# A change to a kernel

A Trainium2 kernel in raw Bass. Each change is traced through the code before it is run; then its result is given, and at the end why.

## The inputs

From the reference program:

~~~python
kernel_name = 'mk_cond_resid_d2_seqx_r2_b13ec0'
~~~

The reference program's inputs, by name, type and shape:

~~~text
x: float32 [8, 1024, 512]
cond_512: float32 [8, 256]
L0_cond_weight: float32 [512, 512]
L0_cond_bias: float32 [512]
L0_cond_affine_w: float32 [512, 256]
L0_cond_affine_b: float32 [512]
L1_cond_k_aff_w: float32 [512, 256]
L1_cond_k_aff_b: float32 [512]
L1_cond_k_w: float32 [512, 512]
L1_cond_k_b: float32 [512]
L1_cond_o_aff_w: float32 [512, 256]
L1_cond_o_aff_b: float32 [512]
L1_cond_o_w: float32 [512, 512]
L1_cond_o_b: float32 [512]
~~~

## The kernel

This version passes the check below. Parts that the changes do not touch are left out, as marked.

~~~python
from contextlib import ExitStack
import concourse.bass as bass
from concourse import mybir
F32 = mybir.dt.float32
F32R = mybir.dt.float32r
ALU = mybir.AluOpType
ACT = mybir.ActivationFunctionType
AX_X = mybir.AxisListType.X
P = 128
HEADS = 16
EPS = 1e-8
CLAMP = 256.0
DMA = 16
def build(nc, xT, condT, wT, affT, aff_b, lin_b, block_ones, token_mask, head_diag, dim_eye, outT):
    F, NT = xT.shape
    SD, B = condT.shape
    HD = F // HEADS
    KB = F // P
    SB = SD // P
    HR = P // HD
    T = 256
    N = NT // T
    PER_BATCH = NT // B // T
    R = P // HD
    TB = T // R
    TG = P // HEADS
    NG = T // TG
    QS = 8
    CT = 4
    PB = 512 // P
    NPB = QS // PB
    DEPTH = 4
    NX1 = DEPTH + 2
    FIRST_LOOP = DEPTH + 2
    NLB = 4
    GAIN = (float(SD) ** -0.5, 1.0, 1.0)
    SCALE = float(HD) ** -0.5
    WARM_END = 14
    WARM_STYLES, WARM_L0 = 9, 24
    POOL_GROUPS = 3
    L0, K, O = range(3)
    assert HR == R == CT == 4 and TG == 8 and NG == 32 and TB == 2 * CT * QS
    xT_v = xT.rearrange("(k p) t -> p k t", p=P)
    outT_v = outT.rearrange("(k p) t -> p k t", p=P)
    with ExitStack() as ctx:
        def sb(name, shape, dt=F32):
            return ctx.enter_context(nc.sbuf_tensor(name, [P] + shape, dt))
        def ps(name, shape):
            return ctx.enter_context(nc.psum_tensor(name, [P] + shape, F32))
        def sem(name):
            return ctx.enter_context(nc.semaphore(name))
# ... lines 52 to 65 left out
        x_sb = sb("x", [2, KB, T])
# ... lines 67 to 71 left out
        k_rhs = sb("k_rhs", [TB, HEADS])
# ... lines 73 to 79 left out
        p_turned = sb("p_turned", [NG, HEADS])
# ... lines 81 to 85 left out
        k_dram = nc.dram_tensor("k_turned", (2, F, T), F32).ap()
        v_dram = nc.dram_tensor("v_turned", (2, P, TB * HEADS), F32).ap()
        y_dram = nc.dram_tensor("y_turned", (2, F, T), F32).ap()
        def halves(t, a, b, n=2):
            names = [f"d{d}" for d in range(len(t.shape) - 1)]
            flat = t.rearrange(f"p {' '.join(names)} -> p ({' '.join(names)})")
            return [flat[:, h * a * b:(h + 1) * a * b].rearrange("p (a b) -> p a b", a=a) for h in range(n)]
# ... lines 93 to 95 left out
        parts = (KB, 2, 2)
        lin_ps = ps("lin_ps", [NLB, 512])
        s_ps = ps("s_ps", [2, 512])
        y_ps = ps("y_ps", [NPB, 512])
        ld_w = [[sem(f"ld_w{l}_{h}") for h in range(parts[l])] for l in range(3)]
        ld_cond, ld_small = sem("ld_cond"), sem("ld_small")
        ld_aff = [sem(f"ld_aff{l}") for l in range(3)]
        ld_x = [sem(f"ld_x{i}") for i in range(2)]
        v_out_landed, v_in_landed = sem("v_out_landed"), sem("v_in_landed")
        k_out_landed, k_in_landed = sem("k_out_landed"), sem("k_in_landed")
        y_out_landed, y_in_landed = sem("y_out_landed"), sem("y_in_landed")
        y_last_landed = [sem(f"y_last_landed{h}") for h in range(2)]
        st_o = [sem(f"st_o{i}") for i in range(2)]
        g_eps, g_pad, g_warm, g_zero = sem("g_eps"), sem("g_pad"), sem("g_warm"), sem("g_zero")
        g_kbd, a_kbd = sem("g_kbd"), sem("a_kbd")
# ... lines 111 to 115 left out
        pe_lin, a_lin = sem("pe_lin"), sem("a_lin")
# ... lines 117 to 120 left out
        pe_s, a_even, v_sc = sem("pe_s"), sem("a_even"), sem("v_sc")
        v_max, v_sub, a_exp = sem("v_max"), sem("v_sub"), sem("a_exp")
        v_sum, v_rcp, v_prob, v_pt = sem("v_sum"), sem("v_rcp"), sem("v_prob"), sem("v_pt")
# ... lines 124 to 126 left out
        v_out = sem("v_out")
        def blocks(l, c, ms=range(KB)):
            return [("lin", l, c, m) for m in ms]
        def one(step, c):
            return [(step, c)]
        def split_done(l, h):
            return sum(parts[:l]) + h + 1
        last = N - 1
        def pe_steps(i):
            return blocks(L0, i) + blocks(O, i - 4) + blocks(K, i) + one("pv", i - 2) + one("scores", i - 1)
        pe_program = (
            [("warm", WARM_STYLES)] + one("styles", L0) + [("warm", WARM_L0)] + blocks(L0, 0, [0, 1]) + one("norms", L0)
            + blocks(L0, 0, [2]) + one("styles", K) + blocks(L0, 0, [3]) + blocks(L0, 1) + one("norms", K)
            + blocks(K, 0) + one("styles", O) + blocks(L0, 2) + blocks(K, 1) + one("norms", O) + blocks(L0, 3)
            + one("scores", 0)
            + blocks(K, 2) + blocks(L0, 4) + one("scores", 1) + one("pv", 0)
            + blocks(K, 3) + blocks(L0, 5) + one("scores", 2) + one("pv", 1)
            + blocks(K, 4) + blocks(O, 0) + one("scores", 3) + one("pv", 2)
            + blocks(K, 5) + blocks(O, 1) + one("scores", 4) + one("pv", 3))
        pe_program += [step for i in range(FIRST_LOOP, last - 1) for step in pe_steps(i)]
        pe_program += (
            blocks(L0, last - 1) + blocks(O, last - 5, [0, 1, 2]) + blocks(K, last - 1) + blocks(L0, last)
            + one("pv", last - 3) + one("scores", last - 2) + blocks(K, last)
            + one("scores", last - 1) + blocks(O, last - 5, [3]) + blocks(O, last - 4, [0]) + one("pv", last - 2)
            + blocks(O, last - 4, [1, 2, 3]) + blocks(O, last - 3, [0, 1]) + one("scores", last)
            + one("pv", last - 1) + blocks(O, last - 3, [2, 3]) + blocks(O, last - 2, [0, 1])
            + one("pv", last) + blocks(O, last - 2, [2, 3]) + blocks(O, last - 1) + [("warm", WARM_END)]
            + blocks(O, last))
        block_no = {}
        for step in pe_program:
            if step[0] == "lin":
                block_no[step[1:]] = len(block_no)
        def done(l, c, m):
            return block_no[(l, c, m)] + 1
        block = ctx.enter_context(nc.Block())
        @block.sync
        def _(sp):
            def load_x(c):
                if c >= 2:
                    sp.wait_ge(v_x1, 2 * (c - 1))
                sp.dma_start(x_sb[:, c % 2], xT_v[:, :, c * T:(c + 1) * T]).then_inc(ld_x[c % 2], DMA)
            def load_affine(l):
                sp.dma_start(aff_v[l], affT[l].rearrange("(s p) f -> p s f", p=P)).then_inc(ld_aff[l], DMA)
            def load_affine_bias(l):
                sp.dma_start(affb_sb[l][:], aff_b[l]).then_inc(ld_aff[l], DMA)
            def load_weights(l, h):
                ks = slice(h * KB // parts[l], (h + 1) * KB // parts[l])
                sp.dma_start(w_raw[l][:, ks], wT[l].rearrange("(k p) f -> p k f", p=P)[:, ks]).then_inc(
                    ld_w[l][h], DMA)
            def k_to_dram(c):
                sp.wait_ge(a_lin, done(K, c, KB - 1))
                if c >= 2:
                    sp.wait_ge(k_in_landed, DMA * HR * (c - 1))
                sp.dma_start(k_dram[c % 2].rearrange("(k p) t -> p k t", p=P), kx_sb[:, c % 2]).then_inc(
                    k_out_landed, DMA)
            def k_from_dram(c):
                sp.wait_ge(k_out_landed, DMA * (c + 1))
                if c:
                    sp.wait_ge(v_krhs, c)
                for r in range(R):
                    t0 = (r % 2 * 2 + r // 2) * TB
                    sp.dma_start(k_st[HD * r:HD * (r + 1)],
                                 k_dram[c % 2].rearrange("(n d) t -> d n t", d=HD)[:, :, t0:t0 + TB]
                                 ).then_inc(k_in_landed, DMA)
            def v_to_dram(c):
                sp.wait_ge(v_krhs, c + 1)
                if c >= 2:
                    sp.wait_ge(v_in_landed, DMA * CT * (c - 1))
                sp.dma_start(v_dram[c % 2], k_rhs[:, :, :].rearrange("p w n -> p (w n)")).then_inc(v_out_landed, DMA)
            def v_from_dram(c):
                sp.wait_ge(v_out_landed, DMA * (c + 1))
                if c:
                    sp.wait_ge(v_v, c)
                src = v_dram[c % 2].rearrange("(r d) (c s) -> d r c s", d=HD, c=CT)
                for ct in range(CT):
                    sp.dma_start(k_v[HD * ct:HD * (ct + 1)].rearrange("p r x n -> p r (x n)"),
                                 src[:, :, ct]).then_inc(v_in_landed, DMA)
            def y_to_dram(c, js=range(HR)):
                sp.wait_ge(a_y, 2 * (c + 1))
                if c >= 2:
                    sp.wait_ge(y_in_landed, DMA * (c - 1))
                for j in js:
                    sp.dma_start(y_dram[c % 2].rearrange("(n d) t -> d n t", d=HD)[:, :, j * TB:(j + 1) * TB],
                                 y_sb[HD * j:HD * (j + 1), :, :, :].rearrange("p n l s -> p n (l s)")
                                 ).then_inc(y_out_landed, DMA)
            def y_from_dram(c, parts=1):
                sp.wait_ge(y_out_landed, DMA * HR * (c + 1))
                if c:
                    sp.wait_ge(a_yhi, 2 * c)
                    sp.wait_ge(v_ylo, 2 * c)
                for h in range(parts):
                    ks = slice(h * KB // parts, (h + 1) * KB // parts)
                    sp.dma_start(yr_sb[:, ks], y_dram[c % 2].rearrange("(k p) t -> p k t", p=P)[:, ks]).then_inc(
                        y_last_landed[h] if parts > 1 else y_in_landed, DMA)
            def store(c, h, parts):
                ks = slice(h * KB // parts, (h + 1) * KB // parts)
                sp.wait_ge(v_out, 2 * c + 2 * (h + 1) // parts)
                sp.dma_start(outT_v[:, ks, c * T:(c + 1) * T], o_sb[:, c % 2, ks]).then_inc(st_o[c % 2], DMA)
            load_affine(L0)
            sp.dma_start(cond_sb[:, :, 0:B], condT.rearrange("(s p) b -> p s b", p=P)).then_inc(ld_cond, DMA)
            load_affine_bias(L0)
            load_x(0)
            for h in range(parts[L0]):
                load_weights(L0, h)
            load_x(1)
            for l in range(3):
                sp.dma_start(bias_sb[l][:], lin_b[l]).then_inc(ld_small, DMA)
            sp.dma_start(tok_mask[:], token_mask).then_inc(ld_small, DMA)
            for l in (K, O):
                load_affine(l)
                load_affine_bias(l)
                for h in range(parts[l]):
                    load_weights(l, h)
            load_x(2)
            load_x(3)
            k_to_dram(0)
            k_from_dram(0)
            load_x(4)
            v_to_dram(0)
            k_to_dram(1)
            k_from_dram(1)
            v_from_dram(0)
            load_x(5)
            v_to_dram(1)
            k_to_dram(2)
            k_from_dram(2)
# ... lines 253 to 280 left out
            k_to_dram(last - 2)
            k_from_dram(last - 2)
            v_from_dram(last - 3)
            y_to_dram(last - 4)
            store(last - 6, 0, 1)
            y_from_dram(last - 4)
            v_to_dram(last - 2)
            k_to_dram(last - 1)
            k_from_dram(last - 1)
            v_from_dram(last - 2)
            y_to_dram(last - 3)
            v_to_dram(last - 1)
            y_from_dram(last - 3)
            k_to_dram(last)
            k_from_dram(last)
            v_from_dram(last - 1)
            store(last - 5, 0, 1)
            y_to_dram(last - 2)
            v_to_dram(last)
            y_from_dram(last - 2)
# ... lines 301 to 311 left out
            for b in range(2):
                sp.wait_ge(st_o[b], DMA * (len(range(b, N, 2)) + (b == last % 2)))
        @block.gpsimd
        def _(pool):
            pool.memset(p_turned[:, 0:TG, :], 0.0).then_inc(g_warm, 1)
            pool.memset(cond_sb[:, :, B:HD], 0.0).then_inc(g_pad, 1)
            for l in range(3):
                pool.memset(style_sq[l][:, :, B:HD], 0.0).then_inc(g_pad, 1)
            pool.memset(eps_sb[:, :], EPS).then_inc(g_eps, 1)
            pool.memset(k_bd[:, :, :, :], 0.0).then_inc(g_zero, 1)
            def spread_k(c):
                pool.wait_ge(v_krhs, c + 1)
                for r in range(POOL_GROUPS):
                    pool.tensor_copy(k_bd[HD * r:HD * (r + 1), r], k_rhs[HD * r:HD * (r + 1)]).then_inc(g_kbd, 1)
            pool.wait_ge(g_zero, 1)
            for c in range(N):
                spread_k(c)
        @block.tensor
        def _(pe):
            operands = {L0: (x_hi, x_lo), K: (x1_hi, x1_lo)}
            split = {L0: (a_xhi, v_xlo), K: (a_x1hi, v_x1lo), O: (a_yhi, v_ylo)}
            def linear(l, c, m):
                n = block_no[(l, c, m)]
                if n >= NLB:
                    pe.wait_ge(a_lin, n - NLB + 1)
                borrowed = l == O or (l, c) == (L0, 1)
                hi, lo = (y_hi[:, c % 2], y_lo[:, c % 2]) if borrowed else operands[l]
                passes = [(k, w, r) for k in range(KB)
                          for w, r in ((w_hi[l], hi), (w_hi[l], lo), (w_lo[l], hi))]
                for q, (k, w, r) in enumerate(passes):
                    if m == 0 and q in (0, len(passes) // 2):
                        h = int(q > 0)
                        pe.wait_ge(split[l][0], 2 * c + h + 1)
                        pe.wait_ge(split[l][1], 2 * c + h + 1)
                    if m == 0 and c == 0 and q % (len(passes) // parts[l]) == 0:
                        h = q * parts[l] // len(passes)
                        pe.wait_ge(a_whi, split_done(l, h))
                        pe.wait_ge(v_wlo, split_done(l, h))
                    mm = pe.matmul(lin_ps[:, n % NLB, 0:T], w[:, k, m * P:(m + 1) * P], r[:, k, :],
                                   start=(q == 0), stop=(q == len(passes) - 1))
                mm.then_inc(pe_lin, 1)
            def warm(n):
                pe.wait_ge(g_warm, 1)
                idle = p_turned[:, 0:TG, :].rearrange("p g h -> p (g h)")
                for _ in range(n):
                    pe.matmul(s_ps[:, 0, 0:P], idle, idle, start=True, stop=True)
            def columns_turned(t, k):
                return t[:, k].rearrange("p (m j i) -> p j m i", j=4, i=HD)
            def styles(l):
                pe.wait_ge(ld_aff[l], DMA * 2)
                if l == 0:
                    pe.wait_ge(ld_cond, DMA)
                    pe.wait_ge(g_pad, 1)
                for s in range(SB):
                    for j in range(4):
                        mm = pe.matmul(y_ps[HD * j:HD * (j + 1), 0, l * P:(l + 1) * P], cond_sb[:, s, :],
                                       columns_turned(aff_v[l], s)[:, j], start=(s == 0), stop=(s == SB - 1))
                mm.then_inc(pe_style, 1)
            def norms(l):
                pe.wait_ge(v_ssq, l + 1)
                pe.wait_ge(a_wsq, l + 1)
                pe.wait_ge(g_pad, l + 2)
                for k in range(KB):
                    for j in range(4):
                        mm = pe.matmul(y_ps[HD * j:HD * (j + 1), 1, l * P:(l + 1) * P], style_sq[l][:, k, :],
                                       columns_turned(w_sq[l], k)[:, j], start=(k == 0), stop=(k == KB - 1))
                mm.then_inc(pe_norm, 1)
            def scores(c):
                pe.wait_ge(g_kbd, POOL_GROUPS * (c + 1))
                pe.wait_ge(a_kbd, (R - POOL_GROUPS) * (c + 1))
                if c:
                    pe.wait_ge(v_sc, c)
                for x in range(2):
                    for q in range(QS // 2):
                        for ct in range(CT):
                            w = (ct * 2 + x) * QS + 2 * q
                            mm = pe.matmul(s_ps[HD * ct:HD * (ct + 1), x, q * P:(q + 1) * P],
                                           k_rhs[:, w:w + 2].rearrange("p w n -> p (w n)"),
                                           k_bd[:, :, w:w + 2].rearrange("p r w n -> p r (w n)"),
                                           start=True, stop=True)
                mm.then_inc(pe_s, 1)
            def pv(c):
                pe.wait_ge(v_pbd, c + 1)
                pe.wait_ge(a_pbd, TG // 2 * (c + 1))
                pe.wait_ge(v_v, c + 1)
                if c == 0:
                    pe.wait_ge(a_norm, 3)
                else:
                    pe.wait_ge(a_y, 2 * c)
                for q in range(QS):
                    for j in range(4):
                        hi, x = j // 2, j % 2
                        grp = ((x * QS // 2 + q // 2) * 2 + hi) * 2 + q % 2
                        mm = pe.matmul(y_ps[HD * j:HD * (j + 1), q // PB, (q % PB) * P:(q % PB + 1) * P],
                                       v_sb[:, c % 2, j * QS + q],
                                       p_bd[:, grp].rearrange("p t h -> p (t h)"), start=True, stop=True)
                mm.then_inc(pe_pv, 1)
            stages = {"warm": warm, "lin": linear, "styles": styles, "norms": norms, "scores": scores, "pv": pv}
            for stage, *args in pe_program:
                stages[stage](*args)
        @block.scalar
        def _(act):
            evacuated = []
            def evacuate(l, c, m, out):
                evacuated.append((l, c, m))
                assert done(l, c, m) == len(evacuated)
                act.wait_ge(pe_lin, done(l, c, m))
                b = c // PER_BATCH
                if c == 0 and m == 0:
# ... lines 421 to 426 left out
            def hi_part(l, c, h, out, src, raised):
                b = c // PER_BATCH
                if c == 0:
                    act.wait_ge(v_style, l + 1)
                for k in range(h * KB // 2, (h + 1) * KB // 2):
                    a = act.activation(out[:, k], src[:, k], ACT.Copy, scale=style[l][:, k, b:b + 1])
                a.then_inc(raised, 1)
            def x_hi_of(c, h):
                act.wait_ge(ld_x[c % 2], DMA * (c // 2 + 1))
                if c >= 2:
                    act.wait_ge(pe_lin, done(L0, c - 1 if c > 2 else 0, KB - 1))
                hi_part(L0, c, h, y_hi[:, 1] if c == 1 else x_hi, x_sb[:, c % 2], a_xhi)
            def weights_hi(l, h):
                ks = slice(h * KB // parts[l], (h + 1) * KB // parts[l])
                act.wait_ge(ld_w[l][h], DMA)
                act.activation(w_hi[l][:, ks], w_raw[l][:, ks], ACT.Copy).then_inc(a_whi, 1)
            def weights_squared(l):
                act.activation(w_sq[l], w_raw[l], ACT.Square).then_inc(a_wsq, 1)
            def roots(l):
                act.wait_ge(pe_norm, l + 1)
                act.activation(norm[l][:].rearrange("p m b -> p (m b)"), y_ps[:, 1, l * P:(l + 1) * P], ACT.Sqrt,
                               bias=eps_sb[:, 0:1]).then_inc(a_norm, 1)
                if l == O:
                    act.preload_act_table_set("natural_log_exp_and_others")
# ... lines 451 to 463 left out
            def x1_hi_of(c, h):
                if c and h == 0:
                    act.wait_ge(pe_lin, done(K, c - 1, KB - 1))
                act.wait_ge(v_x1, 2 * c + h + 1)
                hi_part(K, c, h, x1_hi, x1_sb[:, c % NX1], a_x1hi)
            def y_hi_of(c, h):
                if c == last:
                    act.wait_ge(y_last_landed[h], DMA)
                else:
                    act.wait_ge(y_in_landed, DMA * (c + 1))
                if c >= 2:
                    act.wait_ge(pe_lin, done(O, c - 2, KB - 1))
                hi_part(O, c, h, y_hi[:, c % 2], yr_sb, a_yhi)
            def even_scores(c):
                if c == 0:
                    act.wait_ge(v_wlo, split_done(O, 1))
                    act.wait_ge(v_odd, 1)
                else:
                    act.wait_ge(v_pt, c)
                act.wait_ge(pe_s, c + 1)
                act.activation(sc[:], s_ps[:, :, :].rearrange("p x (g o n) -> p (x g) o n", o=2, n=HEADS)[:, :, 0],
                               ACT.Copy, scale=odd_mask[:, 0:1]).then_inc(a_even, 1)
            def evacuate_y(c, l):
                if c and l == 0:
                    act.wait_ge(y_out_landed, DMA * HR * c)
                act.wait_ge(pe_pv, c + 1)
                act.activation(y_sb[:, :, l].rearrange("p h (c q) -> p h c q", c=CT),
                               y_ps[:, :, :].rearrange("p b (q c l h) -> p l h c (b q)", c=CT, l=2, h=HEADS)[:, l],
                               ACT.Copy).then_inc(a_y, 1)
            def results_to_dram(c):
                act.wait_ge(a_y, 2 * (c + 1))
                act.wait_ge(y_in_landed, DMA * (c - 1))
                for j in range(HR // 2, HR):
                    act.dma_start(y_dram[c % 2].rearrange("(n d) t -> d n t", d=HD)[:, :, j * TB:(j + 1) * TB],
                                  y_sb[HD * j:HD * (j + 1), :, :, :].rearrange("p n l s -> p n (l s)")
                                  ).then_inc(y_out_landed, DMA)
            def exponentials(c):
                act.wait_ge(v_sub, c + 1)
                act.activation(sc[:], sc[:], ACT.Exp, scale=SCALE).then_inc(a_exp, 1)
            def spread_some(c, t):
                act.wait_ge(v_pt, c + 1)
                act.wait_ge(pe_pv, c)
                act.activation(p_bd[:, :, TG // 2 + t, :], p_turned[:], ACT.Copy,
                               scale=tok_mask[:, TG // 2 + t:TG // 2 + t + 1]).then_inc(a_pbd, 1)
            def copy_keys(c):
                if c == 0:
                    act.wait_ge(g_zero, 1)
                act.wait_ge(v_krhs, c + 1)
                for r in range(POOL_GROUPS, R):
                    act.activation(k_bd[HD * r:HD * (r + 1), r], k_rhs[HD * r:HD * (r + 1)], ACT.Copy).then_inc(a_kbd, 1)
            def l0_out(c, m):
                if m == 0 and c >= NX1:
                    act.wait_ge(v_out, 2 * (c - NX1 + 1))
                evacuate(L0, c, m, x1_sb[:, c % NX1, m])
            def k_out(c, m):
                if m == 0 and c >= 2:
                    act.wait_ge(k_out_landed, DMA * (c - 1))
                evacuate(K, c, m, kx_sb[:, c % 2, m])
            def o_out(c, m):
                if m == 0 and c >= 2:
                    act.wait_ge(st_o[c % 2], DMA * (c // 2))
                evacuate(O, c, m, o_sb[:, c % 2, m].rearrange("p (l j s) -> p j l s", l=2, j=4))
            def act_steps(i):
                c0, c1, c2, c3, c4 = range(i, i - 5, -1)
                return [
                    (c2, even_scores), (c0, l0_out, 0), (c2, exponentials), (c0, l0_out, 1), (c0, l0_out, 2),
                    (c0, x1_hi_of, 0), (c0, l0_out, 3), (c4, o_out, 0), (c0, x1_hi_of, 1), (c2, spread_some, 0),
                    (c4, o_out, 1), (c2, spread_some, 1), (i + 1, x_hi_of, 0), (c4, o_out, 2), (c2, spread_some, 2),
                    (i + 1, x_hi_of, 1), (c4, o_out, 3), (c2, spread_some, 3), (c1, copy_keys), (c0, k_out, 0),
                    (c3, y_hi_of, 0), (c0, k_out, 1), (c3, y_hi_of, 1), (c0, k_out, 2), (c0, k_out, 3),
                    (c2, evacuate_y, 0), (c2, evacuate_y, 1)]
            act_head = [
                (0, l0_out, 0), (0, l0_out, 1), (K, weights_hi, 0), (0, l0_out, 2), (0, x1_hi_of, 0), (0, l0_out, 3),
                (K, weights_hi, 1), (0, x1_hi_of, 1), (K, weights_squared), (1, l0_out, 0), (1, l0_out, 1),
                (1, l0_out, 2), (1, l0_out, 3), (K, roots), (2, x_hi_of, 0), (2, x_hi_of, 1), (0, k_out, 0),
                (0, k_out, 1), (0, k_out, 2), (0, k_out, 3), (O, weights_hi, 0), (2, l0_out, 0), (1, x1_hi_of, 0),
                (2, l0_out, 1), (1, x1_hi_of, 1), (2, l0_out, 2), (O, weights_hi, 1), (2, l0_out, 3),
                (O, weights_squared), (3, x_hi_of, 0), (1, k_out, 0), (3, x_hi_of, 1), (1, k_out, 1), (1, k_out, 2),
                (1, k_out, 3), (O, roots), (2, x1_hi_of, 0), (2, x1_hi_of, 1), (0, copy_keys), (3, l0_out, 0),
                (3, l0_out, 1), (3, l0_out, 2), (3, l0_out, 3), (4, x_hi_of, 0), (4, x_hi_of, 1), (0, even_scores),
                (1, copy_keys), (2, k_out, 0), (0, exponentials), (2, k_out, 1), (2, k_out, 2), (2, k_out, 3),
                (3, x1_hi_of, 0), (3, x1_hi_of, 1), (0, spread_some, 0), (4, l0_out, 0), (0, spread_some, 1),
                (0, spread_some, 2), (4, l0_out, 1), (0, spread_some, 3), (4, l0_out, 2), (4, l0_out, 3),
                (5, x_hi_of, 0), (5, x_hi_of, 1), (1, even_scores), (0, evacuate_y, 0), (0, evacuate_y, 1),
                (3, k_out, 0), (1, exponentials), (2, copy_keys), (3, k_out, 1), (3, k_out, 2), (3, k_out, 3),
                (1, spread_some, 0), (4, x1_hi_of, 0), (1, spread_some, 1), (5, l0_out, 0), (4, x1_hi_of, 1),
                (1, spread_some, 2), (5, l0_out, 1), (1, spread_some, 3), (5, l0_out, 2), (5, l0_out, 3),
# ... lines 551 to 559 left out
            act_tail = [
# ... lines 561 to 564 left out
                (last - 3, spread_some, 2), (last - 3, spread_some, 3), (last - 1, k_out, 0), (last - 1, k_out, 1),
                (last - 1, k_out, 2), (last - 1, k_out, 3), (last - 2, copy_keys), (last, l0_out, 0),
                (last - 4, y_hi_of, 0), (last, l0_out, 1), (last - 4, y_hi_of, 1), (last, l0_out, 2),
                (last, x1_hi_of, 0), (last, l0_out, 3), (last, x1_hi_of, 1), (last - 3, evacuate_y, 0),
                (last - 3, evacuate_y, 1), (last - 2, even_scores), (last, k_out, 0), (last - 1, copy_keys),
                (last - 2, exponentials), (last, k_out, 1), (last, k_out, 2), (last, k_out, 3),
                (last - 1, even_scores), (last - 2, spread_some, 0), (last - 3, y_hi_of, 0),
                (last - 2, spread_some, 1), (last - 3, y_hi_of, 1), (last - 2, spread_some, 2),
                (last - 2, spread_some, 3), (last - 5, o_out, 3), (last - 1, exponentials), (last - 4, o_out, 0),
                (last - 2, evacuate_y, 0), (last - 2, evacuate_y, 1), (last, copy_keys), (last - 4, o_out, 1),
                (last - 4, o_out, 2), (last - 1, spread_some, 0), (last - 1, spread_some, 1), (last - 4, o_out, 3),
                (last - 1, spread_some, 2), (last - 1, spread_some, 3), (last - 3, o_out, 0), (last - 3, o_out, 1),
                (last, even_scores), (last - 1, evacuate_y, 0), (last - 1, evacuate_y, 1), (last, exponentials),
                (last - 2, y_hi_of, 0), (last - 2, y_hi_of, 1), (last - 3, o_out, 2), (last - 3, o_out, 3),
                (last - 2, o_out, 0), (last, spread_some, 0), (last, spread_some, 1), (last, spread_some, 2),
                (last, spread_some, 3), (last - 2, o_out, 1), (last, evacuate_y, 0), (last, evacuate_y, 1),
                (last, results_to_dram), (last - 1, y_hi_of, 0), (last - 1, y_hi_of, 1), (last - 2, o_out, 2),
                (last - 2, o_out, 3), (last - 1, o_out, 0), (last - 1, o_out, 1), (last, y_hi_of, 0),
                (last - 1, o_out, 2), (last, y_hi_of, 1), (last - 1, o_out, 3), (last, o_out, 0), (last, o_out, 1),
                (last, o_out, 2), (last, o_out, 3)]
            for c, step, *args in act_head + [s for i in range(FIRST_LOOP, last - 1) for s in act_steps(i)] + act_tail:
                step(c, *args)
        @block.vector
        def _(dve):
            def lo_part(l, c, h, out, src, hi, made, raised):
                b = c // PER_BATCH
                dve.wait_ge(made, 2 * c + h + 1)
                for k in range(h * KB // 2, (h + 1) * KB // 2):
                    v = dve.scalar_tensor_tensor(out=out[:, k], in0=src[:, k], scalar=style[l][:, k, b:b + 1],
                                                 in1=hi[:, k], op0=ALU.mult, op1=ALU.subtract)
                v.then_inc(raised, 1)
            def x_lo_of(c, h):
                hi, lo = (y_hi[:, 1], y_lo[:, 1]) if c == 1 else (x_hi, x_lo)
                lo_part(L0, c, h, lo, x_sb[:, c % 2], hi, a_xhi, v_xlo)
            def x1_lo_of(c, h):
                lo_part(K, c, h, x1_lo, x1_sb[:, c % NX1], x1_hi, a_x1hi, v_x1lo)
            def y_lo_of(c, h):
                lo_part(O, c, h, y_lo[:, c % 2], yr_sb, y_hi[:, c % 2], a_yhi, v_ylo)
            def style_of(l):
                dve.wait_ge(pe_style, l + 1)
                dve.transpose(style_t[:].rearrange("p m b -> p (m b)"), y_ps[:, 0, l * P:(l + 1) * P]).then_inc(v_stt, 1)
                dve.wait_ge(v_stt, l + 1)
                dve.scalar_tensor_tensor(
                    out=style[l][:], in0=style_t[:, :, 0:B], scalar=GAIN[l],
                    in1=affb_sb[l][:].unsqueeze(2).to_broadcast([P, KB, B]),
                    op0=ALU.mult, op1=ALU.add).then_inc(v_style, 1)
                dve.wait_ge(v_style, l + 1)
                dve.tensor_tensor(style_sq[l][:, :, 0:B], style[l][:], style[l][:], ALU.mult).then_inc(v_ssq, 1)
            def weights_lo(l, h):
                ks = slice(h * KB // parts[l], (h + 1) * KB // parts[l])
                dve.wait_ge(a_whi, split_done(l, h))
                dve.tensor_tensor(w_lo[l][:, ks], w_raw[l][:, ks], w_hi[l][:, ks], ALU.subtract).then_inc(v_wlo, 1)
            def demod_of(l):
                dve.wait_ge(a_norm, l + 1)
                dve.transpose(norm_t[:].rearrange("p m b -> p (m b)"),
                              norm[l][:].rearrange("p m b -> p (m b)")).then_inc(v_nt, 1)
                dve.wait_ge(v_nt, l + 1)
                dve.reciprocal(demod[l][:], norm_t[:, :, 0:B]).then_inc(v_demod, 1)
# ... lines 623 to 635 left out
            def turn_k(c):
                dve.wait_ge(k_in_landed, DMA * R * (c + 1))
                if c:
                    dve.wait_ge(pe_s, c)
                    dve.wait_ge(v_out_landed, DMA * c)
                dve.tensor_copy(k_rhs[:].rearrange("p (c x q) n -> p c x q n", c=CT, x=2),
                                k_st[:].rearrange("p n (x c q) -> p c x q n", x=2, c=CT)).then_inc(v_krhs, 1)
# ... lines 643 to 653 left out
            def make_x1(c, h):
                x1h = x1_sb[:, c % NX1, h * half:(h + 1) * half]
                dve.wait_ge(a_lin, done(L0, c, (h + 1) * half - 1))
                dve.tensor_scalar(x1h, x1h, CLAMP, -CLAMP, ALU.min, ALU.max).then_inc(v_clip, 1)
                dve.wait_ge(v_clip, 2 * c + h + 1)
                dve.tensor_tensor(x1h, x1h, x_sb[:, c % 2, h * half:(h + 1) * half], ALU.add).then_inc(v_x1, 1)
            def merge_scores(c):
                dve.wait_ge(a_even, c + 1)
                odd = s_ps[:, :, :].rearrange("p x (g o n) -> p (x g) o n", o=2, n=HEADS)[:, :, 1]
                dve.scalar_tensor_tensor(out=sc[:], in0=odd, scalar=odd_mask[:, 1:2], in1=sc[:],
                                         op0=ALU.mult, op1=ALU.add).then_inc(v_sc, 1)
            def subtract_maxima(c):
                dve.wait_ge(v_sc, c + 1)
                dve.tensor_reduce(out=mx[:], in_=sc[:], axis=AX_X, op=ALU.max).then_inc(v_max, 1)
                dve.wait_ge(v_max, c + 1)
                dve.tensor_tensor(sc[:], sc[:], mx[:].unsqueeze(2).to_broadcast([P, NG, HEADS]),
                                  ALU.subtract).then_inc(v_sub, 1)
            def finish(c, h):
                oh = o_sb[:, c % 2, h * half:(h + 1) * half]
                dve.wait_ge(a_lin, done(O, c, (h + 1) * half - 1))
                dve.tensor_tensor(oh, oh, x1_sb[:, c % NX1, h * half:(h + 1) * half], ALU.add).then_inc(v_out, 1)
            half = KB // 2
            def sums(c):
                dve.wait_ge(a_exp, c + 1)
                dve.tensor_reduce(out=total[:], in_=sc[:], axis=AX_X, op=ALU.add).then_inc(v_sum, 1)
                dve.wait_ge(v_sum, c + 1)
                dve.reciprocal(rcp[:], total[:]).then_inc(v_rcp, 1)
            def normalise(c):
                dve.wait_ge(v_rcp, c + 1)
                dve.tensor_tensor(sc[:], sc[:], rcp[:].unsqueeze(2).to_broadcast([P, NG, HEADS]),
                                  ALU.mult).then_inc(v_prob, 1)
                if c:
                    dve.wait_ge(a_pbd, TG // 2 * c)
                    dve.wait_ge(v_pbd, c)
                dve.wait_ge(v_prob, c + 1)
                dve.transpose(p_turned[:].rearrange("p g h -> p (g h)"),
                              sc[:].rearrange("p g h -> p (g h)")).then_inc(v_pt, 1)
            def spread_probabilities(c):
                dve.wait_ge(v_pt, c + 1)
                dve.wait_ge(pe_pv, c)
                for t in range(TG // 2):
                    v = dve.tensor_scalar(p_bd[:, :, t, :], p_turned[:], tok_mask[:, t:t + 1], None, ALU.mult)
                v.then_inc(v_pbd, 1)
            def dve_steps(i):
                c0, c1, c2, c3, c4 = range(i, i - 5, -1)
                return [
                    (c2, merge_scores), (c2, subtract_maxima), (c0, make_x1, 0), (c2, sums), (c2, normalise),
                    (c0, make_x1, 1), (c0, x1_lo_of, 0), (c0, x1_lo_of, 1), (c2, spread_probabilities), (c1, turn_k),
                    (c2, turn_v), (i + 1, x_lo_of, 0), (i + 1, x_lo_of, 1), (c4, finish, 0), (c4, finish, 1),
                    (c3, y_lo_of, 0), (c3, y_lo_of, 1)]
            dve_head = [
                (K, style_of), (0, make_x1, 0), (K, weights_lo, 0), (0, make_x1, 1), (0, x1_lo_of, 0),
                (K, weights_lo, 1), (0, x1_lo_of, 1), (1, make_x1, 0), (K, demod_of), (1, make_x1, 1),
                (2, x_lo_of, 0), (2, x_lo_of, 1), (O, style_of), (1, x1_lo_of, 0), (1, x1_lo_of, 1), (2, make_x1, 0),
                (O, weights_lo, 0), (2, make_x1, 1), (3, x_lo_of, 0), (3, x_lo_of, 1), (0, turn_k),
                (O, weights_lo, 1), (2, x1_lo_of, 0), (2, x1_lo_of, 1), (O, demod_of), (3, make_x1, 0),
                (3, make_x1, 1), (4, x_lo_of, 0), (4, x_lo_of, 1), (1, turn_k), (0, merge_scores),
                (0, subtract_maxima), (0, sums), (0, normalise), (0, turn_v), (0, spread_probabilities),
                (3, x1_lo_of, 0), (3, x1_lo_of, 1), (4, make_x1, 0), (4, make_x1, 1), (1, merge_scores),
                (1, subtract_maxima), (5, x_lo_of, 0), (5, x_lo_of, 1), (2, turn_k), (1, sums), (1, normalise),
                (1, turn_v), (1, spread_probabilities), (4, x1_lo_of, 0), (4, x1_lo_of, 1), (5, make_x1, 0),
                (5, make_x1, 1), (0, y_lo_of, 0), (0, y_lo_of, 1), (2, merge_scores), (2, subtract_maxima),
                (3, turn_k), (2, sums), (2, normalise), (2, turn_v), (2, spread_probabilities), (5, x1_lo_of, 0),
                (5, x1_lo_of, 1), (6, x_lo_of, 0), (6, x_lo_of, 1), (0, finish, 0), (0, finish, 1), (3, merge_scores),
                (3, subtract_maxima), (3, sums), (1, y_lo_of, 0), (1, y_lo_of, 1), (3, normalise), (4, turn_k),
                (3, turn_v), (3, spread_probabilities), (1, finish, 0), (1, finish, 1), (2, y_lo_of, 0),
                (2, y_lo_of, 1)]
            dve_tail = [
                (last - 3, merge_scores), (last - 3, subtract_maxima), (last - 1, make_x1, 0), (last - 3, sums),
                (last - 1, make_x1, 1), (last - 1, x1_lo_of, 0), (last - 1, x1_lo_of, 1), (last - 3, normalise),
                (last - 3, spread_probabilities), (last, x_lo_of, 0), (last, x_lo_of, 1), (last - 2, turn_k),
                (last - 3, turn_v), (last, make_x1, 0), (last - 4, y_lo_of, 0), (last - 4, y_lo_of, 1),
                (last - 5, finish, 0), (last, make_x1, 1), (last, x1_lo_of, 0), (last, x1_lo_of, 1),
                (last - 2, merge_scores), (last - 1, turn_k), (last - 2, subtract_maxima), (last - 2, sums),
                (last - 2, normalise), (last - 2, spread_probabilities), (last - 2, turn_v), (last - 1, merge_scores),
                (last - 1, subtract_maxima), (last - 5, finish, 1), (last - 3, y_lo_of, 0), (last - 3, y_lo_of, 1),
                (last - 1, sums), (last, turn_k), (last - 1, normalise), (last - 1, spread_probabilities),
                (last - 1, turn_v), (last - 4, finish, 0), (last - 4, finish, 1), (last, merge_scores),
                (last, subtract_maxima), (last, sums), (last - 2, y_lo_of, 0), (last, normalise),
                (last - 2, y_lo_of, 1), (last, spread_probabilities), (last, turn_v), (last - 3, finish, 0),
                (last - 3, finish, 1), (last - 2, finish, 0), (last - 1, y_lo_of, 0), (last - 1, y_lo_of, 1),
                (last - 2, finish, 1), (last - 1, finish, 0), (last, y_lo_of, 0), (last, y_lo_of, 1),
                (last - 1, finish, 1), (last, finish, 0), (last, finish, 1)]
            for c, step, *args in dve_head + [s for i in range(FIRST_LOOP, last - 1) for s in dve_steps(i)] + dve_tail:
                step(c, *args)
SMALL = 3 + 1
_LAYERS = (("L0_cond_weight", "L0_cond_affine_w", "L0_cond_affine_b", "L0_cond_bias"),
           ("L1_cond_k_w", "L1_cond_k_aff_w", "L1_cond_k_aff_b", "L1_cond_k_b"),
           ("L1_cond_o_w", "L1_cond_o_aff_w", "L1_cond_o_aff_b", "L1_cond_o_b"))
def kernel(**inputs):
# ... lines 744 to 747 left out
    B, L, F = x.shape
# ... lines 749 to 755 left out
    HD = F // HEADS
# ... lines 757 to 761 left out
    d = {n: nc.dram_tensor(n, a.shape, mybir.dt.from_np(a.dtype), kind="ExternalInput").ap() for n, a in arrays.items()}
    outT = nc.dram_tensor("outT", (F, B * L), F32, kind="ExternalOutput").ap()
# ... lines 764 to 769 left out
~~~

## The check

Each version is built for the chip and then run in the instruction-level simulator with its race detector on. The run must end, and the outputs must be finite and agree with the reference within bounds. A version can fail by a data race, a semaphore race, a deadlock, NaN or inf, wrong values, a read of memory that it has not written, or a refusal by the build. The simulator fills memory that was never written with NaN and refuses most reads of bytes that still belong to an earlier tile. The race detector takes semaphore waits and drains, with what follows from them, as order. Queue order serves between TensorE's matmuls and transposes, except in the row-tile case below; on another engine it does not order a compute instruction's write after an earlier compute instruction's read, whatever the distance. It also counts as data races, when nothing orders them, two engines on one PSUM bank and 32-partition quadrant, reads included; two matmuls from different row tiles of one tiling mode into one bank and quadrant; and two Pool instructions in which different Q7 cores both read or both write the same 16 partitions, the cores being counted from each operand's start partition. A wait on an engine's compute instruction covers its earlier compute instructions. Most reads of SBUF or PSUM bytes last written under another tensor's name are refused, padding included.

## Change 1, to the kernel above

~~~diff
--- before.py
+++ after.py
@@ -35,8 +35,8 @@
     NLB = 4
     GAIN = (float(SD) ** -0.5, 1.0, 1.0)
     SCALE = float(HD) ** -0.5
-    WARM_END = 14
-    WARM_STYLES, WARM_L0 = 9, 24
+    WARM_PV, WARM_END = 14, 6
+    WARM_STYLES, WARM_L0 = 9, 19
     POOL_GROUPS = 3
     L0, K, O = range(3)
     assert HR == R == CT == 4 and TG == 8 and NG == 32 and TB == 2 * CT * QS
@@ -101,6 +101,7 @@
         ld_cond, ld_small = sem("ld_cond"), sem("ld_small")
         ld_aff = [sem(f"ld_aff{l}") for l in range(3)]
         ld_x = [sem(f"ld_x{i}") for i in range(2)]
+        ld_x0 = [sem(f"ld_x0_{h}") for h in range(2)]
         v_out_landed, v_in_landed = sem("v_out_landed"), sem("v_in_landed")
         k_out_landed, k_in_landed = sem("k_out_landed"), sem("k_in_landed")
         y_out_landed, y_in_landed = sem("y_out_landed"), sem("y_in_landed")
@@ -135,7 +136,7 @@
         def pe_steps(i):
             return blocks(L0, i) + blocks(O, i - 4) + blocks(K, i) + one("pv", i - 2) + one("scores", i - 1)
         pe_program = (
-            [("warm", WARM_STYLES)] + one("styles", L0) + [("warm", WARM_L0)] + blocks(L0, 0, [0, 1]) + one("norms", L0)
+            [("warm", WARM_STYLES)] + one("styles", L0) + [("warm", WARM_L0)] + [("lin", L0, 0, 0, 2)] + one("norms", L0)
             + blocks(L0, 0, [2]) + one("styles", K) + blocks(L0, 0, [3]) + blocks(L0, 1) + one("norms", K)
             + blocks(K, 0) + one("styles", O) + blocks(L0, 2) + blocks(K, 1) + one("norms", O) + blocks(L0, 3)
             + one("scores", 0)
@@ -149,18 +150,23 @@
             + one("pv", last - 3) + one("scores", last - 2) + blocks(K, last)
             + one("scores", last - 1) + blocks(O, last - 5, [3]) + blocks(O, last - 4, [0]) + one("pv", last - 2)
             + blocks(O, last - 4, [1, 2, 3]) + blocks(O, last - 3, [0, 1]) + one("scores", last)
-            + one("pv", last - 1) + blocks(O, last - 3, [2, 3]) + blocks(O, last - 2, [0, 1])
-            + one("pv", last) + blocks(O, last - 2, [2, 3]) + blocks(O, last - 1) + [("warm", WARM_END)]
+            + one("pv", last - 1) + blocks(O, last - 3, [2, 3]) + [("keep_warm", WARM_PV)]
+            + one("pv", last) + blocks(O, last - 2) + blocks(O, last - 1) + [("warm", WARM_END)]
             + blocks(O, last))
         block_no = {}
         for step in pe_program:
             if step[0] == "lin":
-                block_no[step[1:]] = len(block_no)
+                l, c, m, *width = step[1:]
+                for j in range(m, m + sum(width or [1])):
+                    block_no[(l, c, j)] = len(block_no)
         def done(l, c, m):
             return block_no[(l, c, m)] + 1
         block = ctx.enter_context(nc.Block())
         @block.sync
         def _(sp):
+            def load_first_x(h):
+                ks = slice(h * KB // 2, (h + 1) * KB // 2)
+                sp.dma_start(x_sb[:, 0, ks], xT_v[:, ks, 0:T]).then_inc(ld_x0[h], DMA)
             def load_x(c):
                 if c >= 2:
                     sp.wait_ge(v_x1, 2 * (c - 1))
@@ -225,9 +231,10 @@
             load_affine(L0)
             sp.dma_start(cond_sb[:, :, 0:B], condT.rearrange("(s p) b -> p s b", p=P)).then_inc(ld_cond, DMA)
             load_affine_bias(L0)
-            load_x(0)
-            for h in range(parts[L0]):
-                load_weights(L0, h)
+            for h in range(2):
+                load_first_x(h)
+                load_weights(L0, 2 * h)
+                load_weights(L0, 2 * h + 1)
             load_x(1)
             for l in range(3):
                 sp.dma_start(bias_sb[l][:], lin_b[l]).then_inc(ld_small, DMA)
@@ -242,8 +249,8 @@
             k_to_dram(0)
             k_from_dram(0)
             load_x(4)
+            k_to_dram(1)
             v_to_dram(0)
-            k_to_dram(1)
             k_from_dram(1)
             v_from_dram(0)
             load_x(5)
@@ -284,14 +291,14 @@
             y_to_dram(last - 4)
             store(last - 6, 0, 1)
             y_from_dram(last - 4)
+            k_to_dram(last - 1)
             v_to_dram(last - 2)
-            k_to_dram(last - 1)
             k_from_dram(last - 1)
             v_from_dram(last - 2)
             y_to_dram(last - 3)
             v_to_dram(last - 1)
+            k_to_dram(last)
             y_from_dram(last - 3)
-            k_to_dram(last)
             k_from_dram(last)
             v_from_dram(last - 1)
             store(last - 5, 0, 1)
@@ -330,7 +337,7 @@
         def _(pe):
             operands = {L0: (x_hi, x_lo), K: (x1_hi, x1_lo)}
             split = {L0: (a_xhi, v_xlo), K: (a_x1hi, v_x1lo), O: (a_yhi, v_ylo)}
-            def linear(l, c, m):
+            def linear(l, c, m, width=1):
                 n = block_no[(l, c, m)]
                 if n >= NLB:
                     pe.wait_ge(a_lin, n - NLB + 1)
@@ -347,12 +354,19 @@
                         h = q * parts[l] // len(passes)
                         pe.wait_ge(a_whi, split_done(l, h))
                         pe.wait_ge(v_wlo, split_done(l, h))
-                    mm = pe.matmul(lin_ps[:, n % NLB, 0:T], w[:, k, m * P:(m + 1) * P], r[:, k, :],
-                                   start=(q == 0), stop=(q == len(passes) - 1))
-                mm.then_inc(pe_lin, 1)
+                    for j in range(width):
+                        mm = pe.matmul(lin_ps[:, (n + j) % NLB, 0:T], w[:, k, (m + j) * P:(m + j + 1) * P], r[:, k, :],
+                                       start=(q == 0), stop=(q == len(passes) - 1))
+                        if q == len(passes) - 1:
+                            mm.then_inc(pe_lin, 1)
             def warm(n):
                 pe.wait_ge(g_warm, 1)
                 idle = p_turned[:, 0:TG, :].rearrange("p g h -> p (g h)")
+                for _ in range(n):
+                    pe.matmul(s_ps[:, 0, 0:P], idle, idle, start=True, stop=True)
+            def keep_warm(n):
+                pe.wait_ge(v_sc, N)
+                idle = k_rhs[:, 0:TG].rearrange("p w n -> p (w n)")
                 for _ in range(n):
                     pe.matmul(s_ps[:, 0, 0:P], idle, idle, start=True, stop=True)
             def columns_turned(t, k):
@@ -406,7 +420,7 @@
                                        v_sb[:, c % 2, j * QS + q],
                                        p_bd[:, grp].rearrange("p t h -> p (t h)"), start=True, stop=True)
                 mm.then_inc(pe_pv, 1)
-            stages = {"warm": warm, "lin": linear, "styles": styles, "norms": norms, "scores": scores, "pv": pv}
+            stages = {"warm": warm, "keep_warm": keep_warm, "lin": linear, "styles": styles, "norms": norms, "scores": scores, "pv": pv}
             for stage, *args in pe_program:
                 stages[stage](*args)
         @block.scalar
@@ -432,7 +446,10 @@
                     a = act.activation(out[:, k], src[:, k], ACT.Copy, scale=style[l][:, k, b:b + 1])
                 a.then_inc(raised, 1)
             def x_hi_of(c, h):
-                act.wait_ge(ld_x[c % 2], DMA * (c // 2 + 1))
+                if c == 0:
+                    act.wait_ge(ld_x0[h], DMA)
+                else:
+                    act.wait_ge(ld_x[c % 2], DMA * (c // 2 + c % 2))
                 if c >= 2:
                     act.wait_ge(pe_lin, done(L0, c - 1 if c > 2 else 0, KB - 1))
                 hi_part(L0, c, h, y_hi[:, 1] if c == 1 else x_hi, x_sb[:, c % 2], a_xhi)
@@ -541,7 +558,7 @@
                 (O, weights_squared), (3, x_hi_of, 0), (1, k_out, 0), (3, x_hi_of, 1), (1, k_out, 1), (1, k_out, 2),
                 (1, k_out, 3), (O, roots), (2, x1_hi_of, 0), (2, x1_hi_of, 1), (0, copy_keys), (3, l0_out, 0),
                 (3, l0_out, 1), (3, l0_out, 2), (3, l0_out, 3), (4, x_hi_of, 0), (4, x_hi_of, 1), (0, even_scores),
-                (1, copy_keys), (2, k_out, 0), (0, exponentials), (2, k_out, 1), (2, k_out, 2), (2, k_out, 3),
+                (2, k_out, 0), (2, k_out, 1), (0, exponentials), (2, k_out, 2), (1, copy_keys), (2, k_out, 3),
                 (3, x1_hi_of, 0), (3, x1_hi_of, 1), (0, spread_some, 0), (4, l0_out, 0), (0, spread_some, 1),
                 (0, spread_some, 2), (4, l0_out, 1), (0, spread_some, 3), (4, l0_out, 2), (4, l0_out, 3),
                 (5, x_hi_of, 0), (5, x_hi_of, 1), (1, even_scores), (0, evacuate_y, 0), (0, evacuate_y, 1),
@@ -568,17 +585,17 @@
                 (last, x1_hi_of, 0), (last, l0_out, 3), (last, x1_hi_of, 1), (last - 3, evacuate_y, 0),
                 (last - 3, evacuate_y, 1), (last - 2, even_scores), (last, k_out, 0), (last - 1, copy_keys),
                 (last - 2, exponentials), (last, k_out, 1), (last, k_out, 2), (last, k_out, 3),
-                (last - 1, even_scores), (last - 2, spread_some, 0), (last - 3, y_hi_of, 0),
-                (last - 2, spread_some, 1), (last - 3, y_hi_of, 1), (last - 2, spread_some, 2),
-                (last - 2, spread_some, 3), (last - 5, o_out, 3), (last - 1, exponentials), (last - 4, o_out, 0),
-                (last - 2, evacuate_y, 0), (last - 2, evacuate_y, 1), (last, copy_keys), (last - 4, o_out, 1),
-                (last - 4, o_out, 2), (last - 1, spread_some, 0), (last - 1, spread_some, 1), (last - 4, o_out, 3),
+                (last - 2, spread_some, 0), (last - 1, even_scores), (last - 2, spread_some, 1),
+                (last - 2, spread_some, 2), (last - 2, spread_some, 3), (last - 5, o_out, 3), (last - 3, y_hi_of, 0),
+                (last - 1, exponentials), (last - 3, y_hi_of, 1), (last - 4, o_out, 0), (last - 2, evacuate_y, 0),
+                (last - 2, evacuate_y, 1), (last, copy_keys), (last - 4, o_out, 1), (last - 4, o_out, 2),
+                (last - 1, spread_some, 0), (last - 1, spread_some, 1), (last - 4, o_out, 3),
                 (last - 1, spread_some, 2), (last - 1, spread_some, 3), (last - 3, o_out, 0), (last - 3, o_out, 1),
                 (last, even_scores), (last - 1, evacuate_y, 0), (last - 1, evacuate_y, 1), (last, exponentials),
                 (last - 2, y_hi_of, 0), (last - 2, y_hi_of, 1), (last - 3, o_out, 2), (last - 3, o_out, 3),
-                (last - 2, o_out, 0), (last, spread_some, 0), (last, spread_some, 1), (last, spread_some, 2),
-                (last, spread_some, 3), (last - 2, o_out, 1), (last, evacuate_y, 0), (last, evacuate_y, 1),
-                (last, results_to_dram), (last - 1, y_hi_of, 0), (last - 1, y_hi_of, 1), (last - 2, o_out, 2),
+                (last, spread_some, 0), (last, spread_some, 1), (last, spread_some, 2), (last, spread_some, 3),
+                (last, evacuate_y, 0), (last, evacuate_y, 1), (last, results_to_dram), (last - 2, o_out, 0),
+                (last - 1, y_hi_of, 0), (last - 1, y_hi_of, 1), (last - 2, o_out, 1), (last - 2, o_out, 2),
                 (last - 2, o_out, 3), (last - 1, o_out, 0), (last - 1, o_out, 1), (last, y_hi_of, 0),
                 (last - 1, o_out, 2), (last, y_hi_of, 1), (last - 1, o_out, 3), (last, o_out, 0), (last, o_out, 1),
                 (last, o_out, 2), (last, o_out, 3)]
@@ -707,14 +724,14 @@
                 (2, x_lo_of, 0), (2, x_lo_of, 1), (O, style_of), (1, x1_lo_of, 0), (1, x1_lo_of, 1), (2, make_x1, 0),
                 (O, weights_lo, 0), (2, make_x1, 1), (3, x_lo_of, 0), (3, x_lo_of, 1), (0, turn_k),
                 (O, weights_lo, 1), (2, x1_lo_of, 0), (2, x1_lo_of, 1), (O, demod_of), (3, make_x1, 0),
-                (3, make_x1, 1), (4, x_lo_of, 0), (4, x_lo_of, 1), (1, turn_k), (0, merge_scores),
-                (0, subtract_maxima), (0, sums), (0, normalise), (0, turn_v), (0, spread_probabilities),
-                (3, x1_lo_of, 0), (3, x1_lo_of, 1), (4, make_x1, 0), (4, make_x1, 1), (1, merge_scores),
-                (1, subtract_maxima), (5, x_lo_of, 0), (5, x_lo_of, 1), (2, turn_k), (1, sums), (1, normalise),
-                (1, turn_v), (1, spread_probabilities), (4, x1_lo_of, 0), (4, x1_lo_of, 1), (5, make_x1, 0),
-                (5, make_x1, 1), (0, y_lo_of, 0), (0, y_lo_of, 1), (2, merge_scores), (2, subtract_maxima),
-                (3, turn_k), (2, sums), (2, normalise), (2, turn_v), (2, spread_probabilities), (5, x1_lo_of, 0),
-                (5, x1_lo_of, 1), (6, x_lo_of, 0), (6, x_lo_of, 1), (0, finish, 0), (0, finish, 1), (3, merge_scores),
+                (3, make_x1, 1), (4, x_lo_of, 0), (4, x_lo_of, 1), (0, merge_scores), (0, subtract_maxima),
+                (1, turn_k), (0, sums), (0, normalise), (0, turn_v), (0, spread_probabilities), (3, x1_lo_of, 0),
+                (3, x1_lo_of, 1), (4, make_x1, 0), (4, make_x1, 1), (1, merge_scores), (1, subtract_maxima),
+                (5, x_lo_of, 0), (5, x_lo_of, 1), (2, turn_k), (1, sums), (1, normalise), (1, turn_v),
+                (1, spread_probabilities), (4, x1_lo_of, 0), (4, x1_lo_of, 1), (5, make_x1, 0), (5, make_x1, 1),
+                (0, y_lo_of, 0), (0, y_lo_of, 1), (2, merge_scores), (2, subtract_maxima), (3, turn_k), (2, sums),
+                (2, normalise), (2, turn_v), (2, spread_probabilities), (5, x1_lo_of, 0), (5, x1_lo_of, 1),
+                (6, x_lo_of, 0), (6, x_lo_of, 1), (0, finish, 0), (0, finish, 1), (3, merge_scores),
                 (3, subtract_maxima), (3, sums), (1, y_lo_of, 0), (1, y_lo_of, 1), (3, normalise), (4, turn_k),
                 (3, turn_v), (3, spread_probabilities), (1, finish, 0), (1, finish, 1), (2, y_lo_of, 0),
                 (2, y_lo_of, 1)]
@@ -724,14 +741,14 @@
                 (last - 3, spread_probabilities), (last, x_lo_of, 0), (last, x_lo_of, 1), (last - 2, turn_k),
                 (last - 3, turn_v), (last, make_x1, 0), (last - 4, y_lo_of, 0), (last - 4, y_lo_of, 1),
                 (last - 5, finish, 0), (last, make_x1, 1), (last, x1_lo_of, 0), (last, x1_lo_of, 1),
-                (last - 2, merge_scores), (last - 1, turn_k), (last - 2, subtract_maxima), (last - 2, sums),
+                (last - 1, turn_k), (last - 2, merge_scores), (last - 2, subtract_maxima), (last - 2, sums),
                 (last - 2, normalise), (last - 2, spread_probabilities), (last - 2, turn_v), (last - 1, merge_scores),
                 (last - 1, subtract_maxima), (last - 5, finish, 1), (last - 3, y_lo_of, 0), (last - 3, y_lo_of, 1),
                 (last - 1, sums), (last, turn_k), (last - 1, normalise), (last - 1, spread_probabilities),
                 (last - 1, turn_v), (last - 4, finish, 0), (last - 4, finish, 1), (last, merge_scores),
-                (last, subtract_maxima), (last, sums), (last - 2, y_lo_of, 0), (last, normalise),
-                (last - 2, y_lo_of, 1), (last, spread_probabilities), (last, turn_v), (last - 3, finish, 0),
-                (last - 3, finish, 1), (last - 2, finish, 0), (last - 1, y_lo_of, 0), (last - 1, y_lo_of, 1),
+                (last, subtract_maxima), (last, turn_v), (last, sums), (last, normalise),
+                (last, spread_probabilities), (last - 2, y_lo_of, 0), (last - 2, y_lo_of, 1), (last - 3, finish, 0),
+                (last - 3, finish, 1), (last - 1, y_lo_of, 0), (last - 1, y_lo_of, 1), (last - 2, finish, 0),
                 (last - 2, finish, 1), (last - 1, finish, 0), (last, y_lo_of, 0), (last, y_lo_of, 1),
                 (last - 1, finish, 1), (last, finish, 0), (last, finish, 1)]
             for c, step, *args in dve_head + [s for i in range(FIRST_LOOP, last - 1) for s in dve_steps(i)] + dve_tail:
~~~

### Trace

**1. The hunks, in order.**
- Constants: WARM_PV=14, WARM_END=6, WARM_L0=19.
- New semaphores `ld_x0[0..1]`.
- `pe_program` head: one `("lin", L0, 0, 0, 2)` step replaces two blocks.
- `pe_program` tail: `keep_warm` goes before `pv(last)`, and all of O(last-2) goes after it. `block_no` handles a width.
- SP: `load_first_x` fills x_sb slot 0 in halves, interleaved with the L0 weights. `k_to_dram(1)`, `(last-1)` and `(last)` move earlier.
- PE: `linear` takes a width (lin_ps). `keep_warm` reads k_rhs and writes s_ps bank 0.
- ACT: `x_hi_of` waits differ; head and tail are reordered.
- DVE: head and tail are reordered (turn_k, turn_v, y_lo_of, finish).

**2. Wide block.** 16 heads of HD=32 give F=512, KB=4, parts=(4,2,2). `sum(width or [1])` is 2, so (L0,0,0)→0 and (L0,0,1)→1; (L0,0,2) stays 2. There are 12 passes, and `lin_ps[:, (n + j) % NLB, 0:T]` is bank 0 for j=0 and bank 1 for j=1. Do two open groups clear each other's bits? The Trainium skill's PSUM page says `first_mm` clears only the bank holding the output, and the banks differ. At q=11 each j increments pe_lin, giving 1 then 2 in block order, and matmuls complete in program order. The waits at q=0,3,6,9 (weights) and q=0,6 (x halves) stand ahead of both j. n=0 needs no `a_lin` wait, and 1 < NLB as well. Norms still follow both blocks, so evacuation waiting on demodulation sees the same order as before.

**3. First x load.** `load_first_x(h)` moves `x_sb[:, 0, ks]`, shape [128,2,256] on both sides, onto its own semaphore. `x_hi_of(0,h)` waits for `ld_x0[h]` ≥ 16 and reads only k in that half. The other counts: c=1 gives 16·(0+1)=16; c=2 gives 16·1, and load_x(2) is now the first increment of ld_x[0]; c=3 gives 32; c=4 gives 32; c=5 gives 48. All match. Can two loads in flight share a semaphore? load_x(4) waits v_x1 ≥ 6, which follows the use of chunk 2. `x_lo_of` waits a_xhi, and `make_x1(0,*)` follows a_lin, hence PE, hence both halves. load_x(2) overwrites slot 0 only after v_x1 ≥ 2. These close.

**4. keep_warm operands.** `k_rhs[:, 0:TG]` is 8·16=128 fp32 columns, used as both operands and written by turn_k(last). scores(last) has already read it on PE after waiting on g_kbd and a_kbd, which descend from v_krhs. No later turn_k writes it, and v_to_dram only reads. Is s_ps bank 0 still being read? `pe.wait_ge(v_sc, N)` follows merge_scores(last), which waited for a_even N, so both the ACT and DVE readers are finished. Nothing reads s_ps afterwards. Earlier scores writes are on the same queue, with K=128 and so no row tiles. The final `warm` reads p_turned after pv(last), which waited on v_pbd, hence on v_pt.

**5. Can keep_warm deadlock?** It needs merge_scores(last). DVE work ahead of that: finish(last-5,1), y_lo(last-3), sums(last-1), turn_k(last), normalise and spread(last-1), turn_v(last-1), finish(last-4). These need PE work only up to scores(last-1), O(last-4) and earlier. even_scores(last) follows o_out(last-3,0) and (last-3,1) on ACT, both issued on PE before scores(last). No edge reaches PE work after keep_warm.

**6. ACT and PE at the end.** After keep_warm, pv(last) needs spread_some(last,0..3) and spread_probabilities(last). ACT reaches those after y_hi(last-2) and o_out(last-3,2..3), whose matmuls precede keep_warm. evacuate_y(last) and results_to_dram(last) now precede o_out(last-2,0), matching PE, which runs pv(last) before O(last-2). The evacuation sequence O(last-3,3), O(last-2,0..3), O(last-1,0..3) matches `block_no`, so the assert holds. O(last-2,3) needs O(last-3,3) evacuated; O(last-1,0) needs O(last-2,1), plus y_hi(last-1) and y_lo(last-1).

y_hi(last-1) needs y_from_dram(last-1), which needs v_ylo ≥ 2(last-1). y_lo(last-2) follows spread_probabilities(last) and has no cycle in view. y_lo(last-1) now precedes finish(last-2,0), while ACT does o_out(last-2,0), y_hi(last-1), o_out(last-2,1); that agrees.

Does results_to_dram let another increment meet y_from_dram(last-1)'s wait of 64·last on y_out_landed? evacuate_y(last,0) has already waited for that very value on ACT, so the total is complete before the new increments start.

**7. Earlier ACT tail.** spread_some(last-2,0) and even_scores(last-1) both need v_pt ≥ last-1. Parts 1..3 now follow even_scores(last-1), which needs scores(last-1); PE runs that before pv(last-2), the consumer of the spread. o_out(last-5,3) follows K(last) in both orders. exponentials(last-1) now sits before y_hi(last-3,1). It needs subtract_maxima(last-1), which DVE runs before y_lo(last-3). Sound.

**8. DVE moves.** turn_v(last) now runs before sums(last), so the old shelter of spread_probabilities(last) is gone. It overwrites `v_sb[:, last%2]`, last read by pv(last-2). The body of turn_v is left out, but spread_probabilities(last-1), earlier on this queue, waited `pe_pv` ≥ last-1, which covers pv(last-2). Its k_v input needs v_from_dram(last), which needs v_to_dram(last) (after turn_k(last)) and v_v ≥ last. That call sits in SP lines 301 to 311, not shown. One cycle would need y_from_dram(last-1) ahead of it, which the page cannot settle; v_from_dram calls in the printed lines come well before the same stage's later y loads.

turn_k(last-1) before merge_scores(last-2) needs pe_s ≥ last-1, v_out_landed ≥ 16(last-1) and k_from_dram(last-1). None of these depends on that merge. turn_k(1) after merge(0) and subtract(0) delays copy_keys(1), which ACT now places after exponentials(0). L0(4,3) waits for k_out(2,3) behind copy_keys(1), while turn_k(1) needs only scores(0), already past.

**9. SP moves.** k_to_dram(1) waits for K(1), evacuated before copy_keys(0), with no need of v_to_dram(0). k_to_dram(last-1) waits for k_out(last-1,3), ahead of copy_keys(last-2) on ACT; it does not need v_to_dram(last-2). k_to_dram(last) waits for k_out(last,3). Before that ACT does y_hi(last-4), even_scores(last-2), copy_keys(last-1) and exponentials(last-2), all fed by SP steps already issued. y_from_dram(last-3), now behind it, feeds y_hi(last-3), which is later on ACT. Semaphore mixing on k_out_landed is excluded because k_from_dram of the previous chunk waited for the full count first. For k_in_landed, v_krhs gives the same guarantee.

**10. Weighing.** No printed line yields a race or cycle. The riskiest new access is keep_warm's write of s_ps bank 0, closed by `pe.wait_ge(v_sc, N)`; the residual doubt is the unseen SP tail against the earlier turn_v(last). The forecast is a pass.

Verdict before the run: it passes the check (chance of passing: 88 in 100).

### Result

The version passed the check. It also gave the right result on a Trainium2 chip.

## Why change 1 passed

A near version failed with a data race:

~~~text
RaceCondition: Single-core race (core 0)
WRITE(p_turned) without proper synchronization with prior op READ(p_turned) which is PE instruction #6594, but this WRITE is only synchronized with PE instructions through #6556.
Prior Instruction I-8813 :  PE Matmult out=[dt.float32@s_ps_set:[[1024, 128], [1, 128]]] in=[dt.float32@p_turned_set:[[512, 128], [1, 128]], dt.float32@p_turned_set:[[512, 128], [1, 128]]] start_tensor_calc=True stop_tensor_calc=True tile_size=(128, 128) tile_position=(0, 0) 
Current Instruction I-13344 : DVE StreamTranspose wait:S[v_prob]>=32 out=[dt.float32@p_turned_set:[[512, 128], [1, 512]]] in=[dt.float32@sc_set:[[512, 128], [1, 512]]]  update:S[v_pt]++1
~~~

From that version to this one:

~~~diff
--- before.py
+++ after.py
@@ -367,5 +367,7 @@
             def keep_warm(n):
                 pe.wait_ge(v_sc, N)
-                warm(n)
+                idle = k_rhs[:, 0:TG].rearrange("p w n -> p (w n)")
+                for _ in range(n):
+                    pe.matmul(s_ps[:, 0, 0:P], idle, idle, start=True, stop=True)
             def columns_turned(t, k):
                 return t[:, k].rearrange("p (m j i) -> p j m i", j=4, i=HD)
~~~

The easiest place to break was the idle operand of `keep_warm`, matmuls whose result nobody reads. They run while DVE works on the last chunk, so their input must have no writer still to come that lacks a wait on them. Here it is `k_rhs[:, 0:TG]`. Its last printed writer is `turn_k(last)`, and the matmuls come after `scores(last)`, whose waits on `g_kbd` and `a_kbd` descend from that write. `pe.wait_ge(v_sc, N)` closes the other side, the readers of `s_ps`.

The near version called `warm(n)` there and so read `p_turned`. `normalise(last)` transposes into `p_turned` after waits on `v_prob`, `a_pbd` and `v_pbd`; none covers `keep_warm`. The message names that pair: the Matmult reading `p_turned` as PE #6594, and the StreamTranspose with `v_prob>=32`, ordered only through #6556. The 38 between fit 24 matmuls of `blocks(O, last - 3, [2, 3])` plus 14 of `keep_warm`, so #6556 is likely the end of `pv(last - 1)`, known through `evacuate_y(last - 1)`.

The remaining `warm` calls still read `p_turned` safely: the final one follows `pv(last)`, hence `v_pbd` and the transpose. The deciding rule, a write needing a wait that covers the earlier read on another engine, comes from the message.

The trace in hindsight. The forecast was right. Step 4 decided it: it found that no later `turn_k` writes `k_rhs`. Step 10 ranks the `s_ps` write as riskiest, while the near failure lay in the operand read.

Step 6 is false in "O(last-1,0) needs O(last-2,1)": with `n - NLB + 1` the block four back is O(last-2,0). Step 8 is false in "turn_k(1) needs only scores(0)": it also waits for `k_in_landed` 128 and `v_out_landed` 16. Neither changes the finding.

Steps 8 and 10 rested on the left-out SP lines and the body of `turn_v`; the pass settles in the simulator that the earlier `turn_v(last)` neither deadlocks nor races.

To carry over. When filler matmuls are moved in front of work that another engine is still preparing, check that their input operand, not only their output bank, has no writer left that lacks a wait on them.
